# Mamba selective-scan block followed by an RWKV channel-mix feed-forward layer

A Trainium2 kernel in raw Bass, and a series of changes to it. Each change is traced through the code, then its result is given.

The kernel cuts 4 batches of 2048 tokens into 16 chunks of 512 and runs a software pipeline over them: step `t` prepares chunk `t+1`, scans chunk `t`, finishes the Mamba block of chunk `t-1` and the feed-forward part of chunk `t-2`. Inside a step, 16 slots walk the 16 state columns: the scalar engine writes the decay factors into `da_ps`, the vector and Pool engines form `dbx`, the vector engine scans into `hg`, Pool multiplies by C, and the tensor engine sums the columns into `y_ps`. Projections and transposes pass one at a time through the two banks `pre_ps` and `post_ps`, counted by `pre_ready`/`pre_read` and `post_ready`/`post_read`. Every engine has its own program, and all cross-engine order comes from explicit semaphores, whose counts inside the steps are functions of the step and the column or unit. Several tiles that live across steps, such as `xn_tok`, `xT`, `zs`, `delta`, `u` and `xres`, have two halves chosen by the parity of the step.

## The inputs

The reference program's inputs, by name, type and shape:

~~~text
L0_attn_x_in: float32 [4, 2048, 256]
L0_attn_W_in: float32 [256, 512]
L0_attn_W_x: float32 [256, 288]
L0_attn_W_dt: float32 [256, 256]
L0_attn_b_dt: float32 [256]
L0_attn_A_log: float32 [256, 16]
L0_attn_D_param: float32 [256]
L0_attn_W_out: float32 [256, 256]
L0_attn_ln_g: float32 [256]
L0_attn_ln_b: float32 [256]
L0_ffn_W_r: float32 [256, 256]
L0_ffn_W_k: float32 [256, 256]
L0_ffn_W_v: float32 [256, 256]
L0_ffn_mu_r: float32 [256]
L0_ffn_mu_k: float32 [256]
~~~

## The kernel

This version passes the check below.

~~~python
from contextlib import ExitStack
import concourse.bass as bass
from concourse import mybir
P = 128
BATCH, LEN, D = 4, 2048, 256
NS = 16
LC = 512
TB = LC // P
KH = D // P
CPB = LEN // LC
NT = BATCH * CPB
EPS = 1e-5
GN = 4
GROUPS = NS // GN
BG = 2
X_RING = 4
H_RING = 8
DA_BANKS = 4
B_LEAD, C_LAG, Y_LAG = 2, 2, 4
EXP_SET = "natural_log_exp_and_others"
F32 = mybir.dt.float32
ALU = mybir.AluOpType
ACT = mybir.ActivationFunctionType
POOL_COLS = [n for n in range(NS) if n % 2 == 1]
VEC_COLS = [n for n in range(NS) if n % 2 == 0]
def made(cols, n):
    return sum(c <= n for c in cols)
def need(eng, sem, count):
    if not (isinstance(count, int) and count <= 0):
        eng.wait_ge(sem, count)
def mamba_rwkv_layer(nc, x_in, W_in, W_x, W_dt, b_dt, A_log, D_param, W_out, ln_g, ln_b,
                     W_r, W_k, W_v, mu_r, mu_k, out):
    x_v = x_in.rearrange("b (c j p) d -> (b c) p j d", p=P, j=TB)
    out_v = out.rearrange("b (c j p) d -> (b c) p j d", p=P, j=TB)
    bc_dram = nc.dram_tensor("bc_rows_dram", (NT, 2 * NS, LC), F32).ap()
    def halves(w):
        return w.rearrange("(k p) n -> p k n", p=P)
    def column(v):
        return v.rearrange("(k p) -> p k", p=P)
    with ExitStack() as ctx:
        def sb(name, *shape):
            return ctx.enter_context(nc.sbuf_tensor(name, list(shape), F32))
        def ps(name, *shape):
            return ctx.enter_context(nc.psum_tensor(name, list(shape), F32))
        def sem(name):
            return ctx.enter_context(nc.semaphore(name))
        ident = sb("ident", P, P)
        w_in = sb("w_in", P, KH, 2 * D)
        w_bc = sb("w_bc", P, KH, 2 * NS)
        w_dtx = sb("w_dtx", P, KH, D)
        w_out = sb("w_out", P, KH, D)
        w_rT = sb("w_rT", P, KH, D)
        w_kT = sb("w_kT", P, KH, D)
        w_vT = sb("w_vT", P, KH, D)
        bdt = sb("bdt", P, KH)
        a_neg = sb("a_neg", P, KH, NS)
        d_par = sb("d_par", P, KH)
        mur = sb("mur", P, KH)
        muk = sb("muk", P, KH)
        omr = sb("omr", P, KH)
        omk = sb("omk", P, KH)
        g_all = sb("g_all", P, D)
        b_all = sb("b_all", P, D)
        notfirst = sb("notfirst", P, NT)
        neg_half = sb("neg_half", P, TB)
        eps_tile = sb("eps_tile", P, TB)
        x_tok = sb("x_tok", P, TB, D)
        xn_tok = sb("xn_tok", P, 2, TB, D)
        xnT = sb("xnT", P, KH, LC)
        xT = sb("xT", P, 2, KH, LC)
        zs = sb("zs", P, 2, KH, LC)
        bc_rows = sb("bc_rows", 2 * NS, LC)
        relu_v = sb("relu_v", P, KH, LC)
        ln_v = sb("ln_v", P, KH, LC)
        one_e = sb("one_e", P, KH, LC)
        abs_v = sb("abs_v", P, KH, LC)
        delta = sb("delta", P, 2, KH, LC)
        u = sb("u", P, 2, KH, LC)
        st1 = sb("st1", P, TB, 6)
        mv1 = sb("mv1", P, TB, 2)
        rs1 = sb("rs1", P, TB)
        nm1 = sb("nm1", P, TB)
        b_ring = sb("b_ring", P, BG, GN, LC)
        c_ring = sb("c_ring", P, BG, GN, LC)
        dbx = sb("dbx", P, X_RING, KH, LC)
        hg = sb("hg", P, H_RING, KH, LC)
        carry = sb("carry", P, NS, KH)
        keep = sb("keep", P, 2)
        xres = sb("xres", P, 2, TB, D)
        gated = sb("gated", P, KH, LC)
        res = sb("res", P, TB, D)
        st2 = sb("st2", P, TB, 6)
        mv2 = sb("mv2", P, TB, 2)
        rs2 = sb("rs2", P, TB)
        st3 = sb("st3", P, TB, 6)
        mv3 = sb("mv3", P, TB, 2)
        rs3 = sb("rs3", P, TB)
        nm3 = sb("nm3", P, TB)
        hT = sb("hT", P, KH, LC + 1)
        xr = sb("xr", P, KH, LC)
        xk = sb("xk", P, KH, LC)
        kact = sb("kact", P, KH, LC)
        r_out = sb("r_out", P, TB, D)
        wx_raw = c_ring[:, 0, 0:1, :].rearrange("p a (k n) -> p (a k) n", k=KH)
        wdt_raw = c_ring[:, 0, 1:2, :].rearrange("p a (k n) -> p (a k) n", k=KH)
        wxT = c_ring[:, 0, 2:3, :].rearrange("p a (k n) -> p (a k) n", k=KH)
        raw = [b_ring[:, 0, m:m + 1, :].rearrange("p a (k n) -> p (a k) n", k=KH) for m in range(3)]
        y_ps = ps("y_ps", P, KH, LC)
        da_ps = ps("da_ps", P, DA_BANKS, LC)
        pre_ps = ps("pre_ps", P, LC)
        post_ps = ps("post_ps", P, LC)
        post_tok = post_ps[:, :].rearrange("p (s d) -> p s d", d=D)
        names = """w_loaded ident0 ident_done flags0 flags_done half_done a_exped const_done
            dve_waited sp_waited setup_pe setup_ev
            x_loaded xres_loaded bc_stored out_stored
            ln1_stat ln1_mv ln1_ve ln1_rs ln1_nm xn_done pre_ready pre_read bc_rows_done
            abs_done exp_done ln_done nc_done rl_done delta_done u_done
            keep_set scan_done carry_saved da_ready dbx_vec dbx_pool g_ready y_added
            y_read gated_done z_done post_ready post_read res_set xb_done
            ln2_stat ln2_mv ln2_ve ln2_rs ln2_g x2_done
            ln3_stat ln3_mv ln3_ve ln3_rs ln3_nm hn_done prev_done mixed_prev mixed
            relu_k kact_done sig_done rv_done ffn_done""".split()
        s = {name: sem(name) for name in names}
        b_loaded = [sem(f"b_loaded{g}") for g in range(GROUPS)]
        c_loaded = [sem(f"c_loaded{g}") for g in range(GROUPS)]
        block = ctx.enter_context(nc.Block())
        PRE = ["xnT0", "xnT1", "x0", "x1", "bc", "dt0", "dt1", "z0", "z1"]
        POST = ["k0", "k1", "r0", "r1", "wo0", "wo1", "v0", "v1", "hT0", "hT1"]
        POST_A = ["wo0", "wo1", "hT0", "hT1"]
        POST_B = ["k0", "k1", "r0", "r1", "v0", "v1"]
        def pre_count(i, unit):
            return len(PRE) * i + PRE.index(unit) + 1
        def post_count(t, unit):
            if isinstance(t, int) and t == 1:
                return POST_A.index(unit) + 1
            if isinstance(t, int) and t == NT + 1:
                return len(POST_A) + len(POST) * (NT - 1) + POST_B.index(unit) + 1
            return len(POST) * (t - 2) + len(POST_A) + POST.index(unit) + 1
        def steps(eng, step):
            step(-1, 1, pre=True)
            step(0, 0, pre=True, scan=True)
            step(1, 1, pre=True, scan=True, mid=True)
            with eng.Fori(0, (NT - 4) // 2) as pair:
                step(2 * pair + 2, 0, pre=True, scan=True, mid=True, end=True)
                step(2 * pair + 3, 1, pre=True, scan=True, mid=True, end=True)
            step(NT - 2, 0, pre=True, scan=True, mid=True, end=True)
            step(NT - 1, 1, scan=True, mid=True, end=True)
            step(NT, 0, mid=True, end=True)
            step(NT + 1, 1, end=True)
        def column_at(t, par, n, scan, pre, mid):
            if n >= NS:
                return (t + 1, 1 - par, n - NS) if pre else None
            if n < 0:
                return (t - 1, 1 - par, n + NS) if mid else None
            return (t, par, n) if scan else None
        def b_of(n):
            return b_ring[:, n // GN % BG, n % GN:n % GN + 1, :].to_broadcast([P, KH, LC])
        def c_of(n):
            return c_ring[:, n // GN % BG, n % GN:n % GN + 1, :].to_broadcast([P, KH, LC])
        @block.sync
        def _(sp):
            loads = [(w_in[:, :, :], halves(W_in)),
                     (w_bc[:, :, :], halves(W_x)[:, :, D:]),
                     (wx_raw, halves(W_x)[:, :, 0:D]),
                     (wdt_raw, halves(W_dt)),
                     (w_out[:, :, :], halves(W_out)),
                     (raw[0], halves(W_r)), (raw[1], halves(W_k)), (raw[2], halves(W_v)),
                     (a_neg[:, :, :], halves(A_log))]
            loads += [(dst[:, :], v.rearrange("(o d) -> o d", o=1).partition_broadcast(P))
                      for dst, v in ((g_all, ln_g), (b_all, ln_b))]
            sp.dma_start(x_tok[:, :, :], x_v[0]).then_inc(s["x_loaded"], 16)
            for dst, src in loads:
                sp.dma_start(dst, src).then_inc(s["w_loaded"], 16)
            for dst, v in ((bdt, b_dt), (d_par, D_param), (mur, mu_r), (muk, mu_k)):
                sp.dma_start(dst[:, :], column(v), allow_slow_non_contiguous=True).then_inc(s["w_loaded"], 16)
            def arrived(sem, count):
                need(sp, sem, count)
                sp.sem_inc(s["sp_waited"], 1)
            def slot_before(i, g):
                return (i, g - BG) if g >= BG else (i - 1, g + BG)
            def load_b(i, g, first=False):
                if not first:
                    before, at = slot_before(i, g)
                    last = GN * at + GN - 1
                    arrived(s["dbx_vec"], len(VEC_COLS) * before + made(VEC_COLS, last))
                    arrived(s["dbx_pool"], len(POOL_COLS) * before + made(POOL_COLS, last))
                sp.dma_start(b_ring[:, g % BG, :, :],
                             bc_dram[i, GN * g:GN * g + GN, :].partition_broadcast(P)).then_inc(b_loaded[g], 16)
            def load_c(i, g, first=False):
                if not first:
                    before, at = slot_before(i, g)
                    arrived(s["g_ready"], NS * before + GN * at + GN)
                sp.dma_start(c_ring[:, g % BG, :, :],
                             bc_dram[i, NS + GN * g:NS + GN * g + GN, :].partition_broadcast(P)).then_inc(c_loaded[g], 16)
            def step(t, par, pre=False, scan=False, mid=False, end=False):
                start = isinstance(t, int) and t == -1
                if mid:
                    arrived(s["ffn_done"], t - 2)
                    arrived(s["x2_done"], t - 1)
                    sp.dma_start(xres[:, 1 - par, :, :], x_v[t - 1]).then_inc(s["xres_loaded"], 16)
                if scan:
                    if not (isinstance(t, int) and t == 0):
                        load_c(t, 1)
                if pre and not (isinstance(t, int) and t == NT - 2):
                    arrived(s["xn_done"], t + 2)
                    sp.dma_start(x_tok[:, :, :], x_v[t + 2]).then_inc(s["x_loaded"], 16)
                if scan:
                    load_b(t, 2)
                    load_c(t, 2)
                    load_b(t, 3)
                if pre:
                    arrived(s["bc_rows_done"], t + 2)
                    sp.dma_start(bc_dram[t + 1], bc_rows[:, :]).then_inc(s["bc_stored"], 16)
                if end:
                    arrived(s["ffn_done"], t - 1)
                    sp.dma_start(out_v[t - 2], r_out[:, :, :]).then_inc(s["out_stored"], 16)
                if scan:
                    load_c(t, 3)
                if pre:
                    arrived(s["bc_stored"], 16 * (t + 2))
                    if start:
                        arrived(s["setup_ev"], 5)
                    load_b(t + 1, 0, start)
                    load_c(t + 1, 0, start)
                    load_b(t + 1, 1, start)
                    if start:
                        load_c(0, 1, True)
            steps(sp, step)
            sp.wait_ge(s["out_stored"], 16 * NT)
        @block.gpsimd
        def _(pool):
            pool.memset(ident[:, :], 0.0).then_inc(s["ident0"], 1)
            pool.wait_ge(s["ident0"], 1)
            pool.affine_select(out=ident[:, :], in_=ident[:, :], compare_op=ALU.not_equal, fill=1.0, base=0,
                               pattern=[[-1, P]], channel_multiplier=1).then_inc(s["ident_done"], 1)
            pool.memset(eps_tile[:, :], EPS).then_inc(s["half_done"], 1)
            pool.memset(neg_half[:, :], -0.5).then_inc(s["half_done"], 1)
            pool.wait_ge(s["half_done"], 2)
            def rsqrt(var, rs, mv_sem, ve_sem, rs_sem, count):
                need(pool, s[mv_sem], count)
                pool.tensor_tensor(rs[:, :], var, eps_tile[:, :], ALU.add).then_inc(s[ve_sem], 1)
                need(pool, s[ve_sem], count)
                pool.tensor_tensor(rs[:, :], rs[:, :], neg_half[:, :], ALU.pow).then_inc(s[rs_sem], 1)
            def times_b(i, ip, n):
                need(pool, b_loaded[n // GN], 16 * (i + 1))
                need(pool, s["u_done"], i + 1)
                need(pool, s["scan_done"], KH * (NS * i + n - X_RING + 1))
                pool.tensor_tensor(dbx[:, n % X_RING, :, :], u[:, ip, :, :], b_of(n),
                                   ALU.mult).then_inc(s["dbx_pool"], 1)
            def times_c(i, n):
                need(pool, c_loaded[n // GN], 16 * (i + 1))
                need(pool, s["carry_saved"], NS * i + n + 1)
                pool.tensor_tensor(hg[:, n % H_RING, :, :], hg[:, n % H_RING, :, :], c_of(n),
                                   ALU.mult).then_inc(s["g_ready"], 1)
            def step(t, par, pre=False, scan=False, mid=False, end=False):
                nxt = 1 - par
                for n in range(NS):
                    ahead = column_at(t, par, n + B_LEAD, scan, pre, mid)
                    if ahead and ahead[2] in POOL_COLS:
                        times_b(*ahead)
                    behind = column_at(t, par, n - C_LAG, scan, pre, mid)
                    if behind:
                        times_c(behind[0], behind[2])
                    if pre and n == 1:
                        rsqrt(mv1[:, :, 1], rs1, "ln1_mv", "ln1_ve", "ln1_rs", t + 2)
                    if mid and n == 5:
                        need(pool, s["xres_loaded"], 16 * t)
                        pool.tensor_tensor(xres[:, nxt, :, :], xres[:, nxt, :, :],
                                           b_all[:, :].unsqueeze(1).to_broadcast([P, TB, D]),
                                           ALU.add).then_inc(s["xb_done"], 1)
                    if mid and n == 8:
                        rsqrt(mv2[:, :, 1], rs2, "ln2_mv", "ln2_ve", "ln2_rs", t)
                    if mid and n == 10:
                        rsqrt(mv3[:, :, 1], rs3, "ln3_mv", "ln3_ve", "ln3_rs", t)
            steps(pool, step)
        @block.scalar
        def _(act):
            act.wait_ge(s["w_loaded"], 16 * 15)
            act.activation(one_e[:, 0, 0:KH * NS], a_neg[:, :, :].rearrange("p k n -> p (k n)"),
                           ACT.Exp).then_inc(s["a_exped"], 1)
            def norm(dst, src, rs, nm, done):
                for j in range(TB):
                    last = act.activation(dst[:, j, :], src[:, j, :], ACT.Identity,
                                          scale=rs[:, j:j + 1], bias=nm[:, j:j + 1])
                last.then_inc(s[done], 1)
            def exps(i, ip, n):
                need(act, s["delta_done"], i + 1)
                for h in range(KH):
                    need(act, s["scan_done"], KH * (NS * i + n) + h - DA_BANKS + 1)
                    act.activation(da_ps[:, (KH * n + h) % DA_BANKS, :], delta[:, ip, h, :], ACT.Exp,
                                   scale=a_neg[:, h, n:n + 1]).then_inc(s["da_ready"], 1)
            def step(t, par, pre=False, scan=False, mid=False, end=False):
                nxt = 1 - par
                def from_pre(unit, dst):
                    need(act, s["pre_ready"], pre_count(t + 1, unit))
                    act.activation(dst, pre_ps[:, :], ACT.Copy).then_inc(s["pre_read"], 1)
                def relu_k(m):
                    need(act, s["post_ready"], post_count(t, f"k{m}"))
                    act.activation(kact[:, m, :], post_ps[:, :], ACT.Relu).then_inc(s["post_read"], 1)
                def raw_r(v):
                    need(act, s["out_stored"], 16 * (t - 2))
                    need(act, s["post_ready"], post_count(t, f"r{v}"))
                    act.activation(r_out[:, 2 * v:2 * v + 2, :], post_tok, ACT.Copy).then_inc(s["post_read"], 1)
                def softplus_in(m):
                    need(act, s["pre_ready"], pre_count(t + 1, f"dt{m}"))
                    act.activation(abs_v[:, m, :], pre_ps[:, :], ACT.Abs, bias=bdt[:, m:m + 1]).then_inc(s["abs_done"], 1)
                    act.activation(relu_v[:, m, :], pre_ps[:, :], ACT.Relu, bias=bdt[:, m:m + 1]).then_inc(s["pre_read"], 1)
                for n in range(NS):
                    ahead = column_at(t, par, n + 1, scan, pre, mid)
                    if ahead:
                        exps(*ahead)
                    if end and n == 1:
                        relu_k(0)
                    if mid and n == 1:
                        need(act, s["post_ready"], post_count(t - 1, "hT1") if not isinstance(t, int) or t > 1 else 0)
                        act.activation(res[:, :, :], xn_tok[:, nxt, :, :], ACT.Copy).then_inc(s["res_set"], 1)
                    if end and n == 2:
                        relu_k(1)
                        need(act, s["post_read"], post_count(t, "k1"))
                        act.activation(kact[:, :, :], kact[:, :, :], ACT.Square).then_inc(s["kact_done"], 1)
                    if pre and n == 2:
                        need(act, s["ln1_nm"], t + 2)
                        need(act, s["res_set"], t)
                        norm(xn_tok[:, nxt, :, :], x_tok, rs1, nm1, "xn_done")
                    if end and n == 3:
                        raw_r(0)
                    if pre and n in (4, 5):
                        from_pre(f"xnT{n - 4}", xnT[:, n - 4, :])
                    if end and n == 4:
                        raw_r(1)
                        need(act, s["post_read"], post_count(t, "r1"))
                        act.activation(r_out[:, :, :], r_out[:, :, :], ACT.Sigmoid).then_inc(s["sig_done"], 1)
                    if scan and n == 4:
                        need(act, s["pre_read"], pre_count(t, "z1"))
                        act.activation(zs[:, par, :, :], zs[:, par, :, :], ACT.Silu).then_inc(s["z_done"], 1)
                    if pre and n in (7, 8):
                        need(act, s["gated_done"], t)
                        from_pre(f"x{n - 7}", xT[:, nxt, n - 7, :])
                    if pre and n == 9:
                        need(act, s["pre_ready"], pre_count(t + 1, "bc"))
                        need(act, s["bc_stored"], 16 * (t + 1))
                        act.activation(bc_rows[:, :], pre_ps[0:2 * NS, :], ACT.Copy).then_inc(s["pre_read"], 1)
                        need(act, s["pre_read"], pre_count(t + 1, "bc"))
                        act.sem_inc(s["bc_rows_done"], 1)
                    if pre and n == 10:
                        softplus_in(0)
                    if pre and n == 11:
                        softplus_in(1)
                        need(act, s["abs_done"], KH * (t + 2))
                        act.activation(abs_v[:, :, :], abs_v[:, :, :], ACT.Exp, scale=-1.0).then_inc(s["exp_done"], 1)
                        need(act, s["exp_done"], t + 2)
                        act.activation(one_e[:, :, :], abs_v[:, :, :], ACT.Copy, bias=1.0)
                        act.activation(ln_v[:, :, :], abs_v[:, :, :], ACT.Ln, bias=1.0).then_inc(s["ln_done"], 1)
                    if mid and n == 11:
                        need(act, s["ln3_nm"], t)
                        norm(res, xres[:, nxt, :, :], rs3, nm3, "hn_done")
                    if pre and n in (12, 13):
                        from_pre(f"z{n - 12}", zs[:, nxt, n - 12, :])
                    if mid and n in (13, 14):
                        k = n - 13
                        need(act, s["prev_done"], t)
                        need(act, s["post_ready"], post_count(t, f"hT{k}"))
                        act.activation(hT[:, k, 1:LC + 1], post_ps[:, :], ACT.Copy).then_inc(s["post_read"], 1)
                    if mid and n == 14:
                        need(act, s["post_read"], post_count(t, "hT1"))
                        for k in range(KH):
                            act.activation(xr[:, k, :], hT[:, k, 0:LC], ACT.Copy, scale=omr[:, k:k + 1])
                            last = act.activation(xk[:, k, :], hT[:, k, 0:LC], ACT.Copy, scale=omk[:, k:k + 1])
                        last.then_inc(s["mixed_prev"], 1)
            steps(act, step)
        @block.vector
        def _(dve):
            dve.memset(notfirst[:, :], 1.0).then_inc(s["flags0"], 1)
            dve.wait_ge(s["flags0"], 1)
            dve.memset(notfirst[:, 0:NT:CPB], 0.0).then_inc(s["flags_done"], 1)
            dve.memset(carry[:, :, :], 0.0).then_inc(s["flags_done"], 1)
            dve.memset(hT[:, :, LC:LC + 1], 0.0).then_inc(s["flags_done"], 1)
            dve.wait_ge(s["a_exped"], 1)
            dve.tensor_scalar(a_neg[:, :, :].rearrange("p k n -> p (k n)"), one_e[:, 0, 0:KH * NS], -1.0, None,
                              ALU.mult).then_inc(s["const_done"], 1)
            dve.wait_ge(s["w_loaded"], 16 * 15)
            dve.tensor_scalar(omr[:, :], mur[:, :], -1.0, 1.0, ALU.mult, ALU.add).then_inc(s["const_done"], 1)
            dve.tensor_scalar(omk[:, :], muk[:, :], -1.0, 1.0, ALU.mult, ALU.add).then_inc(s["const_done"], 1)
            for n, dst in enumerate([wxT, w_rT, w_kT, w_vT, w_dtx]):
                dve.wait_ge(s["setup_pe"], n + 1)
                bank = (pre_ps, post_ps)[n % 2]
                dve.tensor_copy(dst if n == 0 else dst[:, :, :],
                                bank[:, :].rearrange("p (k n) -> p k n", k=KH)).then_inc(s["setup_ev"], 1)
            dve.wait_ge(s["flags_done"], 3)
            def stats(src, st, mv, stat_sem, mv_sem, count):
                for j in range(TB):
                    last = dve.bn_stats(st[:, j, :], src[:, j, :])
                last.then_inc(s[stat_sem], 1)
                need(dve, s[stat_sem], count)
                dve.sem_inc(s["dve_waited"], 1)
                for j in range(TB):
                    last = dve.bn_aggr(mv[:, j, :], st[:, j, :])
                last.then_inc(s[mv_sem], 1)
            def neg_mean(mv, rs, nm, rs_sem, nm_sem, count):
                need(dve, s[rs_sem], count)
                dve.scalar_tensor_tensor(nm[:, :], mv[:, :, 0], -1.0, rs[:, :], ALU.mult,
                                         ALU.mult).then_inc(s[nm_sem], 1)
            def times_b(i, ip, n):
                need(dve, b_loaded[n // GN], 16 * (i + 1))
                need(dve, s["u_done"], i + 1)
                need(dve, s["scan_done"], KH * (NS * i + n - X_RING + 1))
                dve.tensor_tensor(dbx[:, n % X_RING, :, :], u[:, ip, :, :], b_of(n),
                                  ALU.mult).then_inc(s["dbx_vec"], 1)
            def scans(t, n):
                cols, sem_of = (VEC_COLS, "dbx_vec") if n in VEC_COLS else (POOL_COLS, "dbx_pool")
                need(dve, s[sem_of], len(cols) * t + made(cols, n))
                need(dve, s["carry_saved"], NS * (t - 1) + n + 1)
                need(dve, s["y_added"], NS * t + n - H_RING + 1)
                for h in range(KH):
                    need(dve, s["da_ready"], KH * (NS * t + n) + h + 1)
                    dve.tensor_tensor_scan(hg[:, n % H_RING, h, :], da_ps[:, (KH * n + h) % DA_BANKS, :],
                                           dbx[:, n % X_RING, h, :], carry[:, n, h:h + 1],
                                           ALU.mult, ALU.add).then_inc(s["scan_done"], 1)
            def keep_carry(t, par, n):
                need(dve, s["scan_done"], KH * (NS * t + n + 1))
                dve.tensor_scalar(carry[:, n, :], hg[:, n % H_RING, :, LC - 1], keep[:, par:par + 1], None,
                                  ALU.mult).then_inc(s["carry_saved"], 1)
            def step(t, par, pre=False, scan=False, mid=False, end=False):
                nxt = 1 - par
                def residual(v):
                    need(dve, s["post_ready"], post_count(t, f"wo{v}"))
                    need(dve, s["res_set"], t)
                    dve.tensor_tensor(res[:, 2 * v:2 * v + 2, :], post_tok, res[:, 2 * v:2 * v + 2, :],
                                      ALU.add).then_inc(s["post_read"], 1)
                def gate_v(v):
                    need(dve, s["sig_done"], t - 1)
                    need(dve, s["post_ready"], post_count(t, f"v{v}"))
                    dve.tensor_tensor(r_out[:, 2 * v:2 * v + 2, :], r_out[:, 2 * v:2 * v + 2, :], post_tok,
                                      ALU.mult).then_inc(s["post_read"], 1)
                for n in range(NS):
                    ahead = column_at(t, par, n + 1, scan, pre, mid)
                    if ahead and ahead[2] in VEC_COLS:
                        times_b(*ahead)
                    if scan:
                        scans(t, n)
                        if n == 0:
                            if not (isinstance(t, int) and t == 0):
                                keep_carry(t - 1, nxt, NS - 1)
                            if not (isinstance(t, int) and t == NT - 1):
                                dve.tensor_copy(keep[:, par:par + 1], notfirst[:, bass.ds(t + 1, 1)]).then_inc(s["keep_set"], 1)
                                need(dve, s["keep_set"], t + 1)
                                dve.sem_inc(s["dve_waited"], 1)
                        else:
                            keep_carry(t, par, n - 1)
                    if mid and isinstance(t, int) and t == NT and n == 0:
                        keep_carry(NT - 1, nxt, NS - 1)
                    if pre and n == 0:
                        need(dve, s["x_loaded"], 16 * (t + 2))
                        stats(x_tok, st1, mv1, "ln1_stat", "ln1_mv", t + 2)
                    if pre and n == 2:
                        neg_mean(mv1, rs1, nm1, "ln1_rs", "ln1_nm", t + 2)
                    if mid and n == 4:
                        need(dve, s["y_added"], NS * t)
                        for h in range(KH):
                            last = dve.scalar_tensor_tensor(gated[:, h, :], xT[:, nxt, h, :], d_par[:, h:h + 1],
                                                            y_ps[:, h, :], ALU.mult, ALU.add)
                        last.then_inc(s["y_read"], 1)
                        need(dve, s["y_read"], t)
                        need(dve, s["z_done"], t)
                        dve.tensor_tensor(gated[:, :, :], gated[:, :, :], zs[:, nxt, :, :],
                                          ALU.mult).then_inc(s["gated_done"], 1)
                    if mid and n == 6:
                        residual(0)
                    if mid and n == 7:
                        residual(1)
                        need(dve, s["post_read"], post_count(t, "wo1"))
                        stats(res, st2, mv2, "ln2_stat", "ln2_mv", t)
                        need(dve, s["ln2_mv"], t)
                        for j in range(TB):
                            last = dve.scalar_tensor_tensor(res[:, j, :], res[:, j, :], mv2[:, j, 0:1], g_all[:, :],
                                                            ALU.subtract, ALU.mult)
                        last.then_inc(s["ln2_g"], 1)
                    if end and n == 8:
                        gate_v(0)
                    if end and n == 9:
                        gate_v(1)
                        need(dve, s["post_read"], post_count(t, "v1"))
                        dve.tensor_tensor(r_out[:, :, :], r_out[:, :, :], xres[:, par, :, :],
                                          ALU.add).then_inc(s["ffn_done"], 1)
                    if mid and n == 9:
                        need(dve, s["xb_done"], t)
                        need(dve, s["ln2_rs"], t)
                        need(dve, s["ln2_g"], t)
                        for j in range(TB):
                            last = dve.scalar_tensor_tensor(xres[:, nxt, j, :], res[:, j, :], rs2[:, j:j + 1],
                                                            xres[:, nxt, j, :], ALU.mult, ALU.add)
                        last.then_inc(s["x2_done"], 1)
                        need(dve, s["x2_done"], t)
                        stats(xres[:, nxt, :, :], st3, mv3, "ln3_stat", "ln3_mv", t)
                    if mid and n == 11:
                        neg_mean(mv3, rs3, nm3, "ln3_rs", "ln3_nm", t)
                    if pre and n == 12:
                        need(dve, s["ln_done"], t + 2)
                        dve.scalar_tensor_tensor(one_e[:, :, :].rearrange("p k l -> p (k l)"),
                                                 one_e[:, :, :].rearrange("p k l -> p (k l)"), 1.0,
                                                 abs_v[:, :, :].rearrange("p k l -> p (k l)"),
                                                 ALU.subtract, ALU.subtract).then_inc(s["nc_done"], 1)
                        need(dve, s["nc_done"], t + 2)
                        dve.tensor_tensor(relu_v[:, :, :], relu_v[:, :, :], one_e[:, :, :],
                                          ALU.subtract).then_inc(s["rl_done"], 1)
                        need(dve, s["rl_done"], t + 2)
                        dve.tensor_tensor(delta[:, nxt, :, :], relu_v[:, :, :], ln_v[:, :, :],
                                          ALU.add).then_inc(s["delta_done"], 1)
                    if mid and n == 12:
                        need(dve, s["mixed"], t - 1)
                        dve.tensor_scalar(hT[:, :, 0], hT[:, :, LC], notfirst[:, bass.ds(t - 1, 1)], None,
                                          ALU.mult).then_inc(s["prev_done"], 1)
                    if pre and n == 13:
                        need(dve, s["delta_done"], t + 2)
                        dve.tensor_tensor(u[:, nxt, :, :], delta[:, nxt, :, :], xT[:, nxt, :, :],
                                          ALU.mult).then_inc(s["u_done"], 1)
                    if mid and n == 15:
                        need(dve, s["mixed_prev"], t)
                        for mix, mu in ((xk, muk), (xr, mur)):
                            for k in range(KH):
                                last = dve.scalar_tensor_tensor(mix[:, k, :], hT[:, k, 1:LC + 1], mu[:, k:k + 1],
                                                                mix[:, k, :], ALU.mult, ALU.add)
                        last.then_inc(s["mixed"], 1)
            steps(dve, step)
        @block.tensor
        def _(pe):
            pe.wait_ge(s["ident_done"], 1)
            pe.wait_ge(s["w_loaded"], 16 * 15)
            for n, src in enumerate([wx_raw] + raw):
                bank = (pre_ps, post_ps)[n % 2]
                if n >= 2:
                    pe.wait_ge(s["setup_ev"], n - 1)
                for k in range(KH):
                    for m in range(KH):
                        last = pe.transpose(bank[:, m * D + k * P:m * D + k * P + P], src[:, k, m * P:(m + 1) * P],
                                            ident[:, :])
                last.then_inc(s["setup_pe"], 1)
            pe.wait_ge(s["setup_ev"], 3)
            for m in range(KH):
                for k in range(KH):
                    last = pe.matmul(pre_ps[:, m * D:(m + 1) * D], wxT[:, k, m * P:(m + 1) * P], wdt_raw[:, k, :],
                                     start=k == 0, stop=k == KH - 1)
            last.then_inc(s["setup_pe"], 1)
            pe.wait_ge(s["setup_ev"], 5)
            def add_up(i, n):
                need(pe, s["g_ready"], NS * i + n + 1)
                if n == 0:
                    need(pe, s["y_read"], i)
                for h in range(KH):
                    last = pe.matmul(y_ps[:, h, :], ident[:, :], hg[:, n % H_RING, h, :],
                                     start=n == 0, stop=n == NS - 1)
                last.then_inc(s["y_added"], 1)
            def project(out, w, x, cols):
                for k in range(KH):
                    last = pe.matmul(out, w[:, k, cols], x[:, k, :], start=k == 0, stop=k == KH - 1)
                return last
            def by_token(v, xT_, w):
                for b in range(2):
                    for k in range(KH):
                        last = pe.matmul(post_tok[:, b, :], xT_[:, k, (2 * v + b) * P:(2 * v + b + 1) * P], w[:, k, :],
                                         start=k == 0, stop=k == KH - 1)
                return last
            def turned(bank, src, k):
                for j in range(TB):
                    last = pe.transpose(bank[:, j * P:(j + 1) * P], src[:, j, k * P:(k + 1) * P], ident[:, :])
                return last
            def step(t, par, pre=False, scan=False, mid=False, end=False):
                nxt = 1 - par
                i = t + 1
                def pre_unit(unit):
                    need(pe, s["pre_read"], pre_count(i, unit) - 1)
                    m = int(unit[-1]) if unit != "bc" else 0
                    cols = slice(m * P, (m + 1) * P)
                    if unit in ("xnT0", "xnT1"):
                        need(pe, s["xn_done"], i + 1)
                        last = turned(pre_ps, xn_tok[:, nxt, :, :], m)
                    elif unit in ("x0", "x1"):
                        last = project(pre_ps[:, :], w_in, xnT, cols)
                    elif unit in ("z0", "z1"):
                        last = project(pre_ps[:, :], w_in, xnT, slice(D + m * P, D + (m + 1) * P))
                    elif unit == "bc":
                        last = project(pre_ps[0:2 * NS, :], w_bc, xT[:, nxt, :, :], slice(0, 2 * NS))
                    else:
                        last = project(pre_ps[:, :], w_dtx, xT[:, nxt, :, :], cols)
                    last.then_inc(s["pre_ready"], 1)
                def post_unit(unit):
                    need(pe, s["post_read"], post_count(t, unit) - 1)
                    m = int(unit[-1])
                    cols = slice(m * P, (m + 1) * P)
                    if unit[:2] == "wo":
                        need(pe, s["gated_done"], t)
                        last = by_token(m, gated, w_out)
                    elif unit[:2] == "hT":
                        need(pe, s["hn_done"], t)
                        last = turned(post_ps, res, m)
                    elif unit[0] == "k":
                        need(pe, s["mixed"], t - 1)
                        last = project(post_ps[:, :], w_kT, xk, cols)
                    elif unit[0] == "r":
                        last = by_token(m, xr, w_rT)
                    else:
                        need(pe, s["kact_done"], t - 1)
                        last = by_token(m, kact, w_vT)
                    last.then_inc(s["post_ready"], 1)
                at = {0: ["k0"], 1: ["k1"], 2: ["r0"], 3: ["r1", "xnT0"], 4: ["xnT1"], 5: ["wo0"], 6: ["x0", "wo1"],
                      7: ["x1", "v0"], 8: ["bc", "v1"], 9: ["dt0"], 10: ["dt1"], 11: ["z0"], 12: ["z1", "hT0"],
                      13: ["hT1"]}
                for n in range(NS):
                    for unit in at.get(n, ()):
                        if unit in PRE and pre:
                            pre_unit(unit)
                        if (unit in POST_A and mid) or (unit in POST_B and end):
                            post_unit(unit)
                    behind = column_at(t, par, n - Y_LAG, scan, pre, mid)
                    if behind:
                        add_up(behind[0], behind[2])
            steps(pe, step)
_INS = ["L0_attn_x_in", "L0_attn_W_in", "L0_attn_W_x", "L0_attn_W_dt", "L0_attn_b_dt", "L0_attn_A_log",
        "L0_attn_D_param", "L0_attn_W_out", "L0_attn_ln_g", "L0_attn_ln_b", "L0_ffn_W_r", "L0_ffn_W_k",
        "L0_ffn_W_v", "L0_ffn_mu_r", "L0_ffn_mu_k"]
_OUT = ((BATCH, LEN, D), "float32")
def kernel(**inputs):
    import numpy as _np
    import concourse.bacc as _bacc
    from concourse import mybir as _mybir
    from concourse.bass_utils import run_bass_kernel_spmd as _run
    nc = _bacc.Bacc("TRN2", target_bir_lowering=False, num_devices=1)
    arrays, args = {}, []
    for name in _INS:
        a = _np.ascontiguousarray(inputs[name])
        arrays[f"in_{name}_dram"] = a
        args.append(nc.dram_tensor(f"in_{name}_dram", a.shape, _mybir.dt.from_np(a.dtype), kind="ExternalInput").ap())
    shape, dtype = _OUT
    args.append(nc.dram_tensor("out_0_dram", shape, _mybir.dt.from_np(_np.dtype(dtype)), kind="ExternalOutput").ap())
    mamba_rwkv_layer(nc, *args)
    r = _run(nc, [arrays], core_ids=[0])
    return r.results[0]["out_0_dram"]
~~~

## The check

Each version is built for the chip and then run in the instruction-level simulator with its race detector on. The run must end, and the outputs must be finite and agree with the reference within bounds. A version can fail by a data race (a PSUM bank conflict among them), a semaphore race, a deadlock, NaN or inf, wrong values, a read of memory that it has not written, or a refusal by the build. The simulator fills memory that was never written with NaN and refuses most reads of bytes that still belong to an earlier tile.

## Change 1, to the kernel above

This one passes the check and is taken as given; a later change starts from it.

~~~diff
--- before.py
+++ after.py
@@ -111,15 +111,15 @@
         post_ps = ps("post_ps", P, LC)
         post_tok = post_ps[:, :].rearrange("p (s d) -> p s d", d=D)
         names = """w_loaded ident0 ident_done flags0 flags_done half_done a_exped const_done
-            dve_waited sp_waited setup_pe setup_ev
+            dve_waited sp_waited setup_pe setup_ev ln1_done
             x_loaded xres_loaded bc_stored out_stored
             ln1_stat ln1_mv ln1_ve ln1_rs ln1_nm xn_done pre_ready pre_read bc_rows_done
             abs_done exp_done ln_done nc_done rl_done delta_done u_done
             keep_set scan_done carry_saved da_ready dbx_vec dbx_pool g_ready y_added
             y_read gated_done z_done post_ready post_read res_set xb_done
-            ln2_stat ln2_mv ln2_ve ln2_rs ln2_g x2_done
+            ln2_stat ln2_mv ln2_ve ln2_rs ln2_nm res_normed ln2_g x2_done
             ln3_stat ln3_mv ln3_ve ln3_rs ln3_nm hn_done prev_done mixed_prev mixed
-            relu_k kact_done sig_done rv_done ffn_done""".split()
+            kact_done sig_done ffn_done""".split()
         s = {name: sem(name) for name in names}
         b_loaded = [sem(f"b_loaded{g}") for g in range(GROUPS)]
         c_loaded = [sem(f"c_loaded{g}") for g in range(GROUPS)]
~~~

## Change 2, to the kernel above

~~~diff
--- before.py
+++ after.py
@@ -116,7 +116,7 @@
             ln1_stat ln1_mv ln1_ve ln1_rs ln1_nm xn_done pre_ready pre_read bc_rows_done
             abs_done exp_done ln_done nc_done rl_done delta_done u_done
             keep_set scan_done carry_saved da_ready dbx_vec dbx_pool g_ready y_added
-            y_read gated_done z_done post_ready post_read res_set xb_done
+            y_read gated_done z_done post_ready post_read res_done xb_done
             ln2_stat ln2_mv ln2_ve ln2_rs ln2_g x2_done
             ln3_stat ln3_mv ln3_ve ln3_rs ln3_nm hn_done prev_done mixed_prev mixed
             relu_k kact_done sig_done rv_done ffn_done""".split()
@@ -275,6 +275,7 @@
             steps(pool, step)
         @block.scalar
         def _(act):
+            act.preload_act_table_set(EXP_SET)
             act.wait_ge(s["w_loaded"], 16 * 15)
             act.activation(one_e[:, 0, 0:KH * NS], a_neg[:, :, :].rearrange("p k n -> p (k n)"),
                            ACT.Exp).then_inc(s["a_exped"], 1)
@@ -311,16 +312,13 @@
                         exps(*ahead)
                     if end and n == 1:
                         relu_k(0)
-                    if mid and n == 1:
-                        need(act, s["post_ready"], post_count(t - 1, "hT1") if not isinstance(t, int) or t > 1 else 0)
-                        act.activation(res[:, :, :], xn_tok[:, nxt, :, :], ACT.Copy).then_inc(s["res_set"], 1)
                     if end and n == 2:
                         relu_k(1)
                         need(act, s["post_read"], post_count(t, "k1"))
                         act.activation(kact[:, :, :], kact[:, :, :], ACT.Square).then_inc(s["kact_done"], 1)
                     if pre and n == 2:
                         need(act, s["ln1_nm"], t + 2)
-                        need(act, s["res_set"], t)
+                        need(act, s["res_done"], 2 * t - 2)
                         norm(xn_tok[:, nxt, :, :], x_tok, rs1, nm1, "xn_done")
                     if end and n == 3:
                         raw_r(0)
@@ -333,6 +331,7 @@
                     if scan and n == 4:
                         need(act, s["pre_read"], pre_count(t, "z1"))
                         act.activation(zs[:, par, :, :], zs[:, par, :, :], ACT.Silu).then_inc(s["z_done"], 1)
+                        act.preload_act_table_set(EXP_SET)
                     if pre and n in (7, 8):
                         need(act, s["gated_done"], t)
                         from_pre(f"x{n - 7}", xT[:, nxt, n - 7, :])
@@ -424,9 +423,10 @@
                 nxt = 1 - par
                 def residual(v):
                     need(dve, s["post_ready"], post_count(t, f"wo{v}"))
-                    need(dve, s["res_set"], t)
-                    dve.tensor_tensor(res[:, 2 * v:2 * v + 2, :], post_tok, res[:, 2 * v:2 * v + 2, :],
+                    dve.tensor_tensor(res[:, 2 * v:2 * v + 2, :], post_tok, xn_tok[:, nxt, 2 * v:2 * v + 2, :],
                                       ALU.add).then_inc(s["post_read"], 1)
+                    need(dve, s["post_read"], post_count(t, f"wo{v}"))
+                    dve.sem_inc(s["res_done"], 1)
                 def gate_v(v):
                     need(dve, s["sig_done"], t - 1)
                     need(dve, s["post_ready"], post_count(t, f"v{v}"))
@@ -468,7 +468,6 @@
                         residual(0)
                     if mid and n == 7:
                         residual(1)
-                        need(dve, s["post_read"], post_count(t, "wo1"))
                         stats(res, st2, mv2, "ln2_stat", "ln2_mv", t)
                         need(dve, s["ln2_mv"], t)
                         for j in range(TB):
~~~

The copy of `xn_tok` into `res` goes, `residual` adds from `xn_tok` directly and counts `res_done`, and two `preload_act_table_set` calls appear. Two things are to be checked: whether the `res_done` wait before `norm` covers `residual`'s last read of the `xn_tok` half being overwritten, and whether `residual` writes `res` only after the previous chunk's `hT1` transposes have read it.

At step `t`, `residual(v)` runs in slots 6 and 7 for chunk `t-1` and reads `xn_tok[:, nxt, ...]`, the half that holds chunk `t-1`. The `norm` in slot 2 of the same step writes chunk `t+1` into that half. `res_done` rises twice a step from step 1 on, so the residuals of step `t` bring it to `2 * t`. The wait asks for `2 * t - 2`, which step `t-1` already supplies.

The overwrite is ordered first. In slot 3 the tensor engine waits for `xn_done` at `t + 2`, this very `norm`, for `xnT0`, and only then issues `add_up` for column 15 of chunk `t-1`; the Trainium skill's TensorE page has matmuls complete in program order. Gating waits for `y_added` at `NS * t`, `wo0` waits for `gated_done`, and `residual(0)` waits for `wo0`.

The second place holds: from step 2 on the `wo0` count is `10*(t-2)+9`, five past the previous `hT1`. Steps 1 to 14 have both `pre` and `mid`, so chunks 0 to 13 add the normalised input of the chunk two later, whichever tables the preload calls select.

Verdict: it gives wrong values.

Result: the version gave wrong values.

~~~text
output 0 (4, 2048, 256): relative error 2.153e-01 (under 2e-2 is asked for); farthest at (2, 1062, 150): -3.6276516914367676 for 1.1142274141311646
~~~

## Change 3, on top of change 1

This one passes the check and is taken as given; later changes start from it.

~~~diff
--- before.py
+++ after.py
@@ -17,7 +17,6 @@
 H_RING = 8
 DA_BANKS = 4
 B_LEAD, C_LAG, Y_LAG = 2, 2, 4
-EXP_SET = "natural_log_exp_and_others"
 F32 = mybir.dt.float32
 ALU = mybir.AluOpType
 ACT = mybir.ActivationFunctionType
@@ -64,6 +63,7 @@
         notfirst = sb("notfirst", P, NT)
         neg_half = sb("neg_half", P, TB)
         eps_tile = sb("eps_tile", P, TB)
+        ln_of_1 = sb("ln_of_1", P, 1)
         x_tok = sb("x_tok", P, TB, D)
         xn_tok = sb("xn_tok", P, 2, TB, D)
         xnT = sb("xnT", P, KH, LC)
@@ -117,7 +117,7 @@
             abs_done exp_done ln_done nc_done rl_done delta_done u_done
             keep_set scan_done carry_saved da_ready dbx_vec dbx_pool g_ready y_added
             y_read gated_done z_done post_ready post_read res_set xb_done
-            ln2_stat ln2_mv ln2_ve ln2_rs ln2_nm res_normed ln2_g x2_done
+            ln2_stat ln2_mv ln2_ve ln2_rs ln2_g x2_done
             ln3_stat ln3_mv ln3_ve ln3_rs ln3_nm hn_done prev_done mixed_prev mixed
             kact_done sig_done ffn_done""".split()
         s = {name: sem(name) for name in names}
@@ -278,6 +278,8 @@
             act.wait_ge(s["w_loaded"], 16 * 15)
             act.activation(one_e[:, 0, 0:KH * NS], a_neg[:, :, :].rearrange("p k n -> p (k n)"),
                            ACT.Exp).then_inc(s["a_exped"], 1)
+            act.wait_ge(s["half_done"], 2)
+            act.activation(ln_of_1[:, :], eps_tile[:, 0:1], ACT.Ln, scale=0.0, bias=1.0).then_inc(s["ln1_done"], 1)
             def norm(dst, src, rs, nm, done):
                 for j in range(TB):
                     last = act.activation(dst[:, j, :], src[:, j, :], ACT.Identity,
~~~

## Change 4, on top of change 3

~~~diff
--- before.py
+++ after.py
@@ -503,8 +503,10 @@
                                                  abs_v[:, :, :].rearrange("p k l -> p (k l)"),
                                                  ALU.subtract, ALU.subtract).then_inc(s["nc_done"], 1)
                         need(dve, s["nc_done"], t + 2)
-                        dve.tensor_tensor(relu_v[:, :, :], relu_v[:, :, :], one_e[:, :, :],
-                                          ALU.subtract).then_inc(s["rl_done"], 1)
+                        dve.scalar_tensor_tensor(relu_v[:, :, :].rearrange("p k l -> p (k l)"),
+                                                 relu_v[:, :, :].rearrange("p k l -> p (k l)"), ln_of_1[:, 0:1],
+                                                 one_e[:, :, :].rearrange("p k l -> p (k l)"),
+                                                 ALU.subtract, ALU.subtract).then_inc(s["rl_done"], 1)
                         need(dve, s["rl_done"], t + 2)
                         dve.tensor_tensor(delta[:, nxt, :, :], relu_v[:, :, :], ln_v[:, :, :],
                                           ALU.add).then_inc(s["delta_done"], 1)
~~~

The subtraction of `one_e` from `relu_v` becomes a `scalar_tensor_tensor` that also subtracts the per-partition scalar `ln_of_1`. Two things are to be checked: whether the semaphores the vector engine has waited on by then order the scalar engine's write of `ln_of_1` before this read, and whether the operand order still leaves in `relu_v` the value that `delta` needs.

The scalar engine writes `ln_of_1` in setup, before its first step. The vector engine reads it in slot 12 of a `pre` step, after `need(dve, s["ln_done"], t + 2)`. `ln_done` is raised by the `Ln` into `ln_v` in slot 11 on the scalar engine, later in that same program. The Trainium skill's PSUM page calls the ScalarE queue strict FIFO and says that an increment attached to an engine instruction fires on its completion. At the first use, `t = -1`, the wait is for 1, and that increment lies behind the setup activation. So the scalar is written before the read.

The arguments are `relu_v`, `ln_of_1[:, 0:1]`, `one_e`, with `ALU.subtract` twice, which gives `(relu_v - ln_of_1) - one_e`. The preceding instruction uses the same form for `(one_e - 1.0) - abs_v`, and its completion is waited for through `nc_done` at `t + 2`. `Ln` of 1 is 0, so `relu_v` holds `relu_v - one_e`. `rl_done` rises once per `pre` step, and `delta` adds `ln_v` to that value.

Verdict: it passes the check.

Result: the version passed the check.

## Change 5, on top of change 3

~~~diff
--- before.py
+++ after.py
@@ -389,6 +389,7 @@
                 dve.tensor_copy(dst if n == 0 else dst[:, :, :],
                                 bank[:, :].rearrange("p (k n) -> p k n", k=KH)).then_inc(s["setup_ev"], 1)
             dve.wait_ge(s["flags_done"], 3)
+            dve.wait_ge(s["ln1_done"], 1)
             def stats(src, st, mv, stat_sem, mv_sem, count):
                 for j in range(TB):
                     last = dve.bn_stats(st[:, j, :], src[:, j, :])
@@ -503,8 +504,10 @@
                                                  abs_v[:, :, :].rearrange("p k l -> p (k l)"),
                                                  ALU.subtract, ALU.subtract).then_inc(s["nc_done"], 1)
                         need(dve, s["nc_done"], t + 2)
-                        dve.tensor_tensor(relu_v[:, :, :], relu_v[:, :, :], one_e[:, :, :],
-                                          ALU.subtract).then_inc(s["rl_done"], 1)
+                        dve.scalar_tensor_tensor(relu_v[:, :, :].rearrange("p k l -> p (k l)"),
+                                                 relu_v[:, :, :].rearrange("p k l -> p (k l)"), ln_of_1[:, 0:1],
+                                                 one_e[:, :, :].rearrange("p k l -> p (k l)"),
+                                                 ALU.subtract, ALU.subtract).then_inc(s["rl_done"], 1)
                         need(dve, s["rl_done"], t + 2)
                         dve.tensor_tensor(delta[:, nxt, :, :], relu_v[:, :, :], ln_v[:, :, :],
                                           ALU.add).then_inc(s["delta_done"], 1)
~~~

The vector engine waits once for `ln1_done` in setup, and the subtraction of `one_e` from `relu_v` becomes a `scalar_tensor_tensor` that also subtracts `ln_of_1`. Two things are to be checked: whether the scalar engine can raise `ln1_done` without anything the vector engine does after that wait, and whether the operand order still leaves in `relu_v` the value that `delta` needs.

On the scalar engine, two waits stand before the activation that raises `ln1_done`. `w_loaded` must reach `16 * 15`: the sync engine issues 9 + 2 entries of `loads` and 4 column loads, 15 transfers of 16 each, with no wait in front of them. `half_done` must reach 2, from two Pool memsets that have only Pool's own `ident0` wait in front of them. The `Exp` between the two waits reads `a_neg`, which a load fills. None of this needs the vector engine, so `ln1_done` reaches 1 and `dve.wait_ge(s["ln1_done"], 1)` ends. The five `setup_ev` increments that the tensor and sync engines await are issued before that wait, so it blocks neither of them.

The wait also orders the write of `ln_of_1` before every read of it. The new instruction computes `(relu_v - ln_of_1) - one_e`: first operand, scalar, then second operand, with `ALU.subtract` both times. `nc_done` at `t + 2` covers the write of `one_e`. `Ln` of 1 is 0, so `relu_v - one_e` remains, and after `rl_done` the `delta` line adds `ln_v` to it.

Verdict: it passes the check.

Result: the version passed the check.
